# A change to a kernel

A Trainium2 kernel in raw Bass for eight cores. Each change is traced through the code before it is run; then its result is given, and at the end why.

## The inputs

From the reference program:

~~~python
kernel_name = 'mk_sandwich_d1_jaxref_1024_bd904d'
def setup_inputs(seed: int = 0):
    np.random.seed(seed)
    _w = jnp.asarray
    def _L0_attn_setup():
        import jax, jax.numpy as jnp
        import numpy as np
        B, N, E = (2, 2048, 1024)
        H, D = (16, 64)
        BASE = 10000.0
        EPS = 1e-05
        def _lrpe(x, offset=0):
            x = jax.nn.silu(x)
            b, n, h, d = x.shape
            inv_freq = BASE ** (-(jnp.arange(d // 2, dtype=jnp.float32) * 2.0) / d)
            pos = jnp.arange(n, dtype=jnp.float32) + offset
            ang = pos[:, None] * inv_freq[None, :]
            cos = jnp.cos(ang)[None, :, None, :].astype(x.dtype)
            sin = jnp.sin(ang)[None, :, None, :].astype(x.dtype)
            x1, x2 = (x[..., :d // 2], x[..., d // 2:])
            return jnp.concatenate([x1 * cos - x2 * sin, x1 * sin + x2 * cos], axis=-1)
        key = jax.random.key(seed)
        ks = jax.random.split(key, 8)
        std = 0.02
        return {'x': jax.random.normal(ks[0], (B, N, E), dtype=jnp.float32), 'Wq': jax.random.normal(ks[1], (E, E), dtype=jnp.float32) * std, 'Wk': jax.random.normal(ks[2], (E, E), dtype=jnp.float32) * std, 'Wv': jax.random.normal(ks[3], (E, E), dtype=jnp.float32) * std, 'Wo': jax.random.normal(ks[4], (E, E), dtype=jnp.float32) * std, 'Wg1': jax.random.normal(ks[5], (E, D), dtype=jnp.float32) * std, 'Wg2': jax.random.normal(ks[6], (D, E), dtype=jnp.float32) * std, 'gamma': jnp.ones((E,), dtype=jnp.float32), 'beta': jnp.zeros((E,), dtype=jnp.float32)}
    _L0_attn_in = _L0_attn_setup()
    def _L0_ffn_setup():
        import jax, jax.numpy as jnp
        import numpy as np
        B, F, D, H, E, K = (4, 2048, 1024, 2048, 8, 2)
        key = jax.random.key(seed)
        ks = jax.random.split(key, 9)
        sc = lambda k, shape, fan_in: jax.random.normal(k, shape, jnp.float32) * fan_in ** (-0.5)
        return {'x': jax.random.normal(ks[0], (B, F, D), jnp.float32), 'rw1': sc(ks[1], (D, D), D), 'rb1': jnp.zeros((D,), jnp.float32), 'rw2': sc(ks[2], (D, E), D), 'rb2': jnp.zeros((E,), jnp.float32), 'ew1': sc(ks[3], (E, D, H), D), 'eb1': jnp.zeros((E, H), jnp.float32), 'ew2': sc(ks[4], (E, H, D), H), 'eb2': jnp.zeros((E, D), jnp.float32)}
    _L0_ffn_in = _L0_ffn_setup()
    _d = {
        "L0_attn_x": _L0_attn_in["x"],
        "L0_attn_Wq": _L0_attn_in["Wq"],
        "L0_attn_Wk": _L0_attn_in["Wk"],
        "L0_attn_Wv": _L0_attn_in["Wv"],
        "L0_attn_Wo": _L0_attn_in["Wo"],
        "L0_attn_Wg1": _L0_attn_in["Wg1"],
        "L0_attn_Wg2": _L0_attn_in["Wg2"],
        "L0_attn_gamma": _L0_attn_in["gamma"],
        "L0_attn_beta": _L0_attn_in["beta"],
        "L0_ffn_rw1": _L0_ffn_in["rw1"],
        "L0_ffn_rb1": _L0_ffn_in["rb1"],
        "L0_ffn_rw2": _L0_ffn_in["rw2"],
        "L0_ffn_rb2": _L0_ffn_in["rb2"],
        "L0_ffn_ew1": _L0_ffn_in["ew1"],
        "L0_ffn_eb1": _L0_ffn_in["eb1"],
        "L0_ffn_ew2": _L0_ffn_in["ew2"],
        "L0_ffn_eb2": _L0_ffn_in["eb2"],
    }
    _x0 = _d["L0_attn_x"]
    _d["L0_attn_x"] = jax.random.normal(jax.random.fold_in(jax.random.key(seed), 1), (8, 4096, 1024), dtype=_x0.dtype)
    del _x0
    return _d
~~~

## The kernel

This version passes the check below. Parts that the changes do not touch are left out, as marked.

~~~python
import numpy as np
import ml_dtypes
from contextlib import ExitStack
import concourse.bass as bass
import concourse.mybir as mybir
from concourse.bass_utils import run_bass_kernel_spmd
F32 = mybir.dt.float32
BF16 = mybir.dt.bfloat16
U32 = mybir.dt.uint32
AF = mybir.ActivationFunctionType
ALU = mybir.AluOpType
AX = mybir.AxisListType
NB, NTOK, E = 8, 4096, 1024
H, D = 16, 64
C = 128
NCH = NTOK // C
KT = E // 128
NEXP, DH = 8, 2048
KT2 = DH // 128
EPS = 1e-5
RBASE = 10000.0
UNIT = 128
TB = 2 * UNIT
NPAIR, NSINGLE = 32, 7
NBLK = NPAIR + NSINGLE
NEVEN = 20
FIRST1 = 25
NCOL = 2 * NEVEN
NPAD = TB
NROW = NEXP * NTOK + NBLK * TB
NIT = NCH + 3
GROUPS = [(4 * g, 4) for g in range(7)] + [(28, 3), (31, 1)]
NG = len(GROUPS)
NX = 7
NT = 3
NL = 8
NY = 12
SKIP = 4096
# ... lines 39 to 51 left out
class Steps:
    def __init__(self, eng, sem):
        self.eng, self.sem, self.n = eng, sem, 0
    def done(self, inst):
        inst.then_inc(self.sem, 1)
        self.n += 1
    def wait(self):
        self.eng.wait_ge(self.sem, self.n)
def transpose_order():
    uses = [("ln", 0)]
    for i in range(NIT):
        for kind, c in (("t", i - 3), ("o", i - 2), ("ln", i + 1), ("q", i), ("k", i)):
            if 0 <= c < NCH and (kind, c) != ("ln", 0):
                uses.append((kind, c))
    return {use: n + 1 for n, use in enumerate(uses)}
def group_of(c):
    return next(g for g, (first, n) in enumerate(GROUPS) if first <= c < first + n)
def r1_tiles(i):
    if i < 6:
        return None, ()
    if i >= NCH:
        return 6 + i - NCH, range(4 if i == NCH else 0, KT)
    m = (i - 6) % 4 * 2
    return (i - 6) // 4, (m, m + 1)
def logits_group(i):
    if i > NCH:
        return 6 + i - NCH - 1
    return (i - 10) // 4 if i >= 10 and (i - 10) % 4 == 0 else None
def ranks_group(i):
    return (i - 11) // 4 if i >= 11 and (i - 11) % 4 == 0 and i < NCH else None
def ranks_late(i):
    return 6 + i - NCH - 1 if i > NCH else None
def count(n, buffers):
    return len(range(n, NCH, buffers))
def halves(b):
    return (1,) if b >= FIRST1 and b % 2 == 1 else (0, 1)
def upto(b):
    return sum(len(halves(n)) for n in range(b))
def nth(b, j):
    return upto(b) + halves(b).index(j) + 1
def pairs_upto(b):
    return sum(len(halves(n)) == 2 for n in range(b))
def user_of(b, j):
    return b - 1 if j in halves(b - 1) else b - 2
def sums_of(b, j):
    return j if len(halves(b)) == 2 else 0
def same_parity(b):
    return sum(len(halves(n)) for n in range(b % 2, b + 1, 2))
TR = transpose_order()
def build():
    nc = bass.Bass("TRN2", target_bir_lowering=False)
    dt = nc.dram_tensor
    x = dt("x", [NTOK, E], F32, kind="ExternalInput")
    Wq = dt("Wq", [E, E], F32, kind="ExternalInput")
    Wk = dt("Wk", [E, E], F32, kind="ExternalInput")
    Wv = dt("Wv", [E, E], F32, kind="ExternalInput")
    Wo = dt("Wo", [E, E], F32, kind="ExternalInput")
    Wg1 = dt("Wg1", [E, D], F32, kind="ExternalInput")
    Wg2 = dt("Wg2", [D, E], F32, kind="ExternalInput")
    gamma_fm = dt("gamma_fm", [128, KT], F32, kind="ExternalInput")
    beta_fm = dt("beta_fm", [128, KT], F32, kind="ExternalInput")
    rw1 = dt("rw1", [E, E], F32, kind="ExternalInput")
    rb1_fm = dt("rb1_fm", [128, KT], F32, kind="ExternalInput")
    rw2 = dt("rw2", [E, NEXP], F32, kind="ExternalInput")
    rb2_b = dt("rb2_b", [128, NEXP], F32, kind="ExternalInput")
    ew1 = dt("ew1", [NEXP * 128, KT * DH], F32, kind="ExternalInput")
    eb1_rows = dt("eb1_rows", [NEXP * 128, KT2], F32, kind="ExternalInput")
    ew2 = dt("ew2", [NEXP * 128, KT2 * E], F32, kind="ExternalInput")
    eb2 = dt("eb2", [NEXP, E], F32, kind="ExternalInput")
    cosr = dt("cosr", [C, NCH * 32], F32, kind="ExternalInput")
    sinr = dt("sinr", [C, NCH * 32], F32, kind="ExternalInput")
    triu_in = dt("triu", [C, C], F32, kind="ExternalInput")
    ltri_in = dt("ltri", [C, C], F32, kind="ExternalInput")
    ident_in = dt("ident", [C, C], F32, kind="ExternalInput")
    out = dt("out", [NTOK, E], F32, kind="ExternalOutput")
    x1s = dt("x1s", [NTOK, E], F32, kind="Internal")
    ts_ = dt("ts", [NTOK + NPAD, E], BF16, kind="Internal")
    ys = dt("ys", [NTOK + NPAD, E], F32, kind="Internal")
    slots = dt("slots", [NROW, 3], F32, kind="Internal")
    w1s = dt("w1s", [NEXP * 128, KT * DH], BF16, kind="Internal")
    w2s = dt("w2s", [NEXP * 128, KT2 * E], BF16, kind="Internal")
    with ExitStack() as ctx:
        def sb(name, shape, d):
            return ctx.enter_context(nc.sbuf_tensor(name, shape, d))
        def ps(name, shape, d):
            return ctx.enter_context(nc.psum_tensor(name, shape, d))
        def sem(name):
            return ctx.enter_context(nc.semaphore(name))
        half = KT * DH
        wA = sb("wA", [128, 2 * half], BF16)
        wB = sb("wB", [128, 2 * half], BF16)
        w1b = [wA[:, 0:half], wB[:, 0:half]]
        w2b = [wA[:, half:2 * half], wB[:, half:2 * half]]
        def square(w, n):
            return w[:, n * KT * E:(n + 1) * KT * E].rearrange("p (k n) -> p k n", k=KT)
# ... lines 147 to 154 left out
        def carver():
            taken = [0]
            def take(n, d=BF16):
                o, m = taken[0], n * (2 if d == F32 else 1)
                taken[0] = o + m
                v = scr[:, o:o + m]
                return v.bitcast(F32) if d == F32 else v
            return take
# ... lines 163 to 184 left out
        used = [0]
        def temp(n, d=F32):
            o = used[0]
            m = n if d == F32 else n // 2
            used[0] = o + m
            return room[:, o:o + m] if d == F32 else room[:, o:o + m].bitcast(d)
        cmp = temp(NEXP * 32, BF16).rearrange("p (x i) -> p x i", x=NEXP)
        nn = temp(2 * NEXP).rearrange("p (a x) -> p a x", a=2)
        Sn = temp(NEXP)
        cum = temp(2 * NEXP).rearrange("p (a x) -> p a x", a=2)
        wgt = temp(2 * NEXP).rearrange("p (a x) -> p a x", a=2)
        m1, qq = temp(1), temp(1)
        G = temp(2 * NCOL * 8, BF16).rearrange("p (a c x) -> p a c x", a=2, x=8)
        Gn = temp(2 * NCOL * 8, BF16).rearrange("p (a c x) -> p a c x", a=2, x=8)
        es = temp(2 * NCOL).rearrange("p (a c) -> p a c", a=2)
        ss = temp(2 * NCOL).rearrange("p (a c) -> p a c", a=2)
        isS, bey, ee, vv, tt, same, wf = [temp(NCOL) for _ in range(7)]
        fS = temp(8)
        take = carver()
        xg = [take(2 * E).rearrange("p (a n) -> p a n", a=2) for _ in range(2)]
        xT = [take(KT * TB).rearrange("p (k t) -> p k t", k=KT) for _ in range(2)]
        hT = take(KT2 * TB).rearrange("p (k t) -> p k t", k=KT2)
        yo = take(2 * E, F32).rearrange("p (a n) -> p a n", a=2)
        eb2b = [take(E, F32) for _ in range(2)]
        x1x = take(5 * E, F32).rearrange("p (a n) -> p a n", a=5)
        take = carver()
# ... lines 211 to 213 left out
        def x1_of(c):
            if c < 24:
                return x1h[c // 8][:, c % 8, :], c // 8
            return (x1x[:, c - 24, :], 3) if c < 29 else (x1l[:, c - 29, :], 4)
# ... lines 218 to 254 left out
        rR = sb("rR", [128, NCOL], F32)
        oS = sb("oS", [128, 8], F32)
        pcol = sb("pcol", [128, 1], F32)
        ones8 = sb("ones8", [128, NEXP], F32)
        lidx = sb("lidx", [128, NCOL], U32)
        lidx1 = sb("lidx1", [128, 8], U32)
        eidx = sb("eidx", [128, NCOL], U32)
        bidx = sb("bidx", [128, NCOL], U32)
        widx = sb("widx", [128, NCOL], U32)
        lst = [sb(f"lst{i}", [128, 2, 3], F32) for i in range(NL)]
        eb1b = [sb(f"eb1b{i}", [128, KT2], F32) for i in range(4)]
        init = og[:, 0:768].rearrange("p (i c) -> p i c", c=3)
        zero = sb("zero", [128, E // 2], F32)
        zpad = rt
        pa = ps("pa", [128, 1024], F32)
        pb = ps("pb", [128, 1024], F32)
        pc = ps("pc", [128, 1024], F32)
        pT = ps("pT", [128, KT, C], BF16)
        pS = ps("pS", [128, 512], F32)
# ... lines 274 to 280 left out
        id_in, rw_in = sem("id_in"), sem("rw_in")
        misc_in = sem("misc_in")
        tab_in = sem("tab_in")
        x_in = [sem(f"x_in{n}") for n in range(NX)]
        x1_out = [sem(f"x1_out{n}") for n in range(NX)]
        t_out = [sem(f"t_out{n}") for n in range(NT)]
        y_zero = sem("y_zero")
        cast0_out = [sem("cast0_out0"), sem("cast0_out1")]
        cast_out = sem("cast_out")
        list_out, pad_out = sem("list_out"), sem("pad_out")
        slot_out = sem("slot_out")
        g_init, v_init = sem("g_init"), sem("v_init")
        v_step, g_step = sem("v_step"), sem("g_step")
        mv_done = [sem(f"mv_done{n}") for n in range(4)]
        rs_done = [sem(f"rs_done{n}") for n in range(4)]
        ln1_done, oln_done, t_done = sem("ln1_done"), sem("oln_done"), sem("t_done")
        tr_mm, tr_ev = sem("tr_mm"), sem("tr_ev")
        q_mm, k_mm, v_mm, g1_mm, g2_mm = [sem(n) for n in ("q_mm", "k_mm", "v_mm", "g1_mm", "g2_mm")]
        q_silu, k_silu, v_ev, g1_ev, th_done = [sem(n) for n in (
# ... lines 300 to 317 left out
        w1_in = [sem("w1_in0"), sem("w1_in1")]
        w2_in = [sem("w2_in0"), sem("w2_in1")]
        w1_pre, w2_pre = sem("w1_pre"), sem("w2_pre")
# ... lines 321 to 329 left out
        def prog_sync(e):
# ... lines 331 to 349 left out
            e.dma_start(ts_[NTOK:NTOK + NPAD, :].rearrange("(p a) n -> p (a n)", a=2), zb
                        ).then_inc(pad_out, 16)
            for a in range(2):
                e.dma_start(ys[NTOK + a * 128:NTOK + (a + 1) * 128, :], zpad).then_inc(pad_out, 16)
            e.wait_ge(v_init, 3)
            e.wait_ge(wv_in, 16)
            for c in range(4, NX):
                e.dma_start(xb[c], x[c * C:(c + 1) * C, :]).then_inc(x_in[c], 16)
            for i in range(NIT):
                c = i - 3
                if c >= 0:
                    e.wait_ge(t_done, c + 1)
                    e.dma_start(ts_[c * C:(c + 1) * C, :], tb[c % NT]).then_inc(t_out[c % NT], 16)
                c = i - 2
                if 0 <= c < NCH:
# ... lines 365 to 375 left out
                if i == NCH:
                    e.wait_ge(cast0_out[0], 16)
                    e.wait_ge(k_mm, NCH)
                    e.dma_start(w1b[0], w1s[0:128, :]).then_inc(w1_pre, 16)
                if i == NIT - 1:
                    e.wait_ge(cast0_out[1], 16)
                    e.wait_ge(v_mm, NCH)
                    e.wait_ge(ao_mm, NCH)
                    e.dma_start(w2b[0], w2s[0:128, :]).then_inc(w2_pre, 16)
            for n in range(NX):
                e.wait_ge(x1_out[n], 16 * count(n, NX))
            x1v = x1s[:, :].rearrange("(c p) n -> p c n", p=C)
            e.wait_ge(h_mm, KT2 * (NBLK - 1))
            e.dma_start(x1x, x1v[:, 24:29, :]).then_inc(x1_in[3], 16)
            e.dma_start(x1h[0], x1v[:, 0:8, :]).then_inc(x1_in[0], 16)
            e.wait_ge(o_mm, upto(NBLK - 1))
            e.dma_start(x1h[1], x1v[:, 8:16, :]).then_inc(x1_in[1], 16)
            e.wait_ge(h_mm, KT2 * NBLK)
            e.dma_start(x1h[2], x1v[:, 16:24, :]).then_inc(x1_in[2], 16)
            e.wait_ge(y_add[0], 16 * NBLK)
# ... lines 396 to 403 left out
        def prog_gpsimd(e):
            def load(dst, src, signal):
                e.dma_start(dst, src[:, :].rearrange("(k p) n -> p k n", p=128)
                            ).then_inc(signal, 16)
            e.dma_start(identbf[:, :], ident_in[:, :]).then_inc(id_in, 16)
            load(Wq_bf, Wq, wq_in)
# ... lines 410 to 418 left out
            def rstd(kind, n, eps, nmr):
                e.wait_ge(mv_done[kind], n)
                step.done(e.tensor_scalar(ve[:, kind, 1:2], mv[:, kind, 1:2], eps, None, ALU.add))
                step.done(e.tensor_scalar(ve[:, kind, 0:1], mv[:, kind, 0:1], -1.0, None, ALU.mult))
                step.wait()
                step.done(e.tensor_tensor(rs[:, kind, 0:1], ve[:, kind, 1:2], mhalf[:, :], ALU.pow))
                step.wait()
                e.tensor_tensor(nmr, ve[:, kind, 0:1], rs[:, kind, 0:1], ALU.mult
                                ).then_inc(rs_done[kind], 1)
            step.done(e.memset(mhalf[:, :], -0.5))
            step.wait()
            rstd(X, 1, EPS, rs[:, X, 1:2])
            iu = init.bitcast(U32)
# ... lines 432 to 458 left out
            def scatter(c):
                g = group_of(c)
                if c == 0:
                    e.wait_ge(list_out, 32)
                    e.wait_ge(g_init, 17)
                if c == GROUPS[g][0]:
                    e.wait_ge(ridx_done, g + 1)
                    e.wait_ge(pay_done, g + 1)
                for k in range(2):
                    e.indirect_dma_start(
                        slots[:, :], bass.IndirectOffsetOnAxis(ridx[:, c, k:k + 1], 0),
                        pay[:, c, k, :], None).then_inc(slot_out, 16)
            for i in range(NIT):
                if i + 1 < NCH:
                    e.wait_ge(ln1_done, i + 1)
                    rstd(X, i + 2, EPS, rs[:, X, 1:2])
                if i % 2 == 0 and i < 4 * NEXP:
                    n = i // 4
                    rows = slice(n * 128, (n + 1) * 128)
                    signal = cast_out if n else cast0_out[i // 2 % 2]
                    if i % 4 == 0:
                        e.dma_start(w1s[rows, :], ew1[rows, :], max_dma_last_dim=8192
                                    ).then_inc(signal, 16)
                    else:
                        e.dma_start(w2s[rows, :], ew2[rows, :], max_dma_last_dim=8192
                                    ).then_inc(signal, 16)
                if 12 <= i < NCH:
                    scatter(i - 12)
                elif i in (NCH, NCH + 1):
                    for n in range(2):
                        scatter(20 + 2 * (i - NCH) + n)
                elif i == NIT - 1:
                    for c in range(24, 28):
                        scatter(c)
                c = i
# ... lines 494 to 520 left out
            for q in range(NCH // 2):
# ... lines 522 to 526 left out
                step.done(e.tensor_scalar(ve[:, k, 0], mv[:, k, 0], -1.0, None, ALU.mult))
                step.wait()
                step.done(e.tensor_tensor(rs[:, k, 0], ve[:, k, 1],
                                          mhalf[:, :].to_broadcast([128, 2]), ALU.pow))
                step.wait()
                step.done(e.tensor_tensor(ve[:, k, 0], ve[:, k, 0], rs[:, k, 0], ALU.mult))
                step.wait()
                e.tensor_tensor(rs[:, k, 1], ve[:, k, 0], nm3[:, 2 * q:2 * q + 2], ALU.add
                                ).then_inc(frs_done, 1)
        def blocks_gpsimd(e):
            last_row, last_token = e.to_reg(NEXP * 128 - 1), e.to_reg(NTOK + NPAD - 1)
            last_expert = e.to_reg(NEXP - 1)
            def list_in(b):
                if len(halves(b)) == 2:
                    e.indirect_dma_start(
                        lst[b % NL][:, :, :].rearrange("p a c -> p (a c)"), None,
                        slots[:, :].rearrange("(r a) c -> r (a c)", a=2),
                        bass.IndirectOffsetOnAxis(lidx[:, b:b + 1], 0)).then_inc(lst_in[b % NL], 16)
                else:
                    n = (b - FIRST1) // 2
                    e.indirect_dma_start(
                        lst[b % NL][:, 1, :], None, slots[:, :],
                        bass.IndirectOffsetOnAxis(lidx1[:, n:n + 1], 0)).then_inc(lst_in[b % NL], 16)
            def tokens_in(b):
                e.wait_ge(lst_in[b % NL], 16 * (b // NL + 1))
                ids = lst[b % NL][:, :, :].bitcast(U32)
                for j in halves(b):
                    e.indirect_dma_start(
                        xg[b % 2][:, j, :], None, ts_[:, :],
                        bass.IndirectOffsetOnAxis(ids[:, j, 0:1], 0)).then_inc(xg_in[b % 2], 16)
            def bias1_in(b):
                e.indirect_dma_start(
                    eb1b[b % 4][:, :], None, eb1_rows[:, :],
                    bass.IndirectOffsetOnAxis(eidx[:, b:b + 1], 0)).then_inc(eb1_in[b % 4], 16)
            def bias2_in(b):
                e.indirect_dma_start(
                    eb2b[b % 2], None, eb2[:, :],
                    bass.IndirectOffsetOnAxis(bidx[:, b:b + 1], 0),
                    bounds_check=last_expert, oob_is_err=False).then_inc(eb2_in[b % 2], 16)
            def weights_in(b, dst, table, signal):
                e.indirect_dma_start(
                    dst[b % 2], None, table[:, :],
                    bass.IndirectOffsetOnAxis(widx[:, b:b + 1], 0),
                    bounds_check=last_row, oob_is_err=False).then_inc(signal[b % 2], 16)
            e.wait_ge(table_done, 1)
            e.wait_ge(slot_out, 16 * 2 * NCH)
            for b in range(4):
                list_in(b)
            for b in range(2):
                bias1_in(b)
            e.wait_ge(pad_out, 48)
            for n in range(NT):
                e.wait_ge(t_out[n], 16 * count(n, NT))
            tokens_in(0)
            e.wait_ge(cast_out, 16 * 2 * (NEXP - 1))
            e.wait_ge(r1_mm, NG * KT)
            weights_in(1, w1b, w1s, w1_in)
            e.wait_ge(w1_pre, 16)
            weights_in(0, w1b, w1s, w1_in)
            tokens_in(1)
            e.wait_ge(w2_pre, 16)
            weights_in(0, w2b, w2s, w2_in)
            for n in range(NX):
                e.wait_ge(x1_out[n], 16 * count(n, NX))
            e.wait_ge(l_mm, NG)
            weights_in(1, w2b, w2s, w2_in)
            for b in range(2):
                bias2_in(b)
            e.wait_ge(y_zero, 16 * NCH)
            for b in range(NBLK):
                if b + 4 < NBLK:
                    list_in(b + 4)
                if b + 2 < NBLK:
                    if b >= 2:
                        e.wait_ge(h_ev, KT2 * (b - 1))
                    bias1_in(b + 2)
                    e.wait_ge(xt_mm, upto(b + 1))
                    e.wait_ge(base_done, upto(b + 1))
                    tokens_in(b + 2)
                    e.wait_ge(h_mm, KT2 * (b + 1))
                    weights_in(b + 2, w1b, w1s, w1_in)
                if b > 0:
                    e.wait_ge(y_add[0], 16 * b)
                    e.wait_ge(y_add[1], 16 * pairs_upto(b))
                ids = lst[b % NL][:, :, :].bitcast(U32)
                for j in halves(b):
                    n = sums_of(b, j)
                    e.wait_ge(o_ev, nth(b, j))
                    e.indirect_dma_start(
                        ys[:, :], bass.IndirectOffsetOnAxis(ids[:, j, 0:1], 0), yo[:, n, :], None,
                        bounds_check=last_token, compute_op=ALU.add).then_inc(y_add[n], 16)
                if b + 2 < NBLK:
                    weights_in(b + 2, w2b, w2s, w2_in)
                    bias2_in(b + 2)
        def prog_tensor(e):
            def transposes(src, kind, c):
                n = TR[(kind, c)]
                e.wait_ge(tr_ev, n - 1)
                for j in range(KT):
                    t = e.transpose(pT[:, j, :], src[:, j * 128:(j + 1) * 128], identbf[:, :])
                t.then_inc(tr_mm, 1)
            def project(dst, lhs, w, signal):
                for nh in range(2):
                    for k in range(KT):
                        m = e.matmul(dst[:, nh * 512:(nh + 1) * 512], lhs[:, k, :],
                                     w[:, k, nh * 512:(nh + 1) * 512],
                                     start=(k == 0), stop=(k == KT - 1))
                m.then_inc(signal, 1)
            def energies(c, a):
                for j in range(4):
                    tile = 4 * a + j
                    for par in range(2):
                        rows = slice(64 * par, 64 * par + 64)
                        col = par * 512 + j * 128
                        m = e.matmul(pa[:, col:col + 128], kT[rows, tile, :], qT[rows, tile, :],
                                     start=True, stop=True)
                m.then_inc(en_mm, 1)
# ... lines 644 to 651 left out
            for i in range(NIT):
# ... lines 653 to 664 left out
                if g is not None:
                    e.wait_ge(r1_ev, (g + 1) * KT)
                    e.wait_ge(th_done, min(i, NCH))
                    if i > NCH:
                        e.wait_ge(og_done, NCH)
# ... lines 670 to 711 left out
                if 0 <= c < NCH:
                    if c == 0:
                        e.wait_ge(wo_in, 16)
                    e.wait_ge(tr_ev, TR[("o", c)])
                    e.wait_ge(k_silu, min(i + 1, NCH))
                    e.wait_ge(x1_done, c)
                    for nh in range(2):
# ... lines 719 to 737 left out
                if 0 <= c < NCH:
                    e.wait_ge(mask_done, 4 * (c + 1))
                    e.wait_ge(v_ev, min(i + 1, NCH))
                    e.wait_ge(th_done, min(i, NCH))
                    e.wait_ge(sbf_done, 2 * c)
                    for j in range(KT):
# ... lines 744 to 766 left out
                for m in ms:
# ... lines 768 to 770 left out
                    if m % 2 == 0:
                        e.wait_ge(tr_ev, TR[("t", first + n - 1)])
                        e.wait_ge(mask_done, 4 * min(i, NCH))
                    else:
                        e.wait_ge(g1_ev, min(i + 1, NCH))
                    if tiles >= 2:
                        e.wait_ge(r1_ev, tiles - 1)
# ... lines 778 to 804 left out
        def logits(e, g):
            e.wait_ge(l_ev, g)
            for s in range(GROUPS[g][1]):
                for k in range(KT):
                    mm = e.matmul(pl[:, s * NEXP:(s + 1) * NEXP], r1b[:, k, s * C:(s + 1) * C],
                                  rw2_bf[:, k, :], start=(k == 0), stop=(k == KT - 1))
            mm.then_inc(l_mm, 1)
        def ranks(e, g):
# ... lines 813 to 826 left out
            e.matmul(at, ones128[:, :], carry[:, :].unsqueeze(1).to_broadcast([128, n, NEXP]),
                     start=False, stop=True, skip_group_check=True).then_inc(rank_mm, 1)
        def blocks_tensor(e):
            e.wait_ge(x1_done, NCH)
            e.wait_ge(tr_ev, len(TR))
            e.wait_ge(sbf_done, 2 * NCH)
            for b in range(NBLK):
                if b == 0:
                    tokens_t(e, 0)
                    e.wait_ge(table_done, 1)
                if b == 0:
                    e.wait_ge(w1_pre, 16)
                e.wait_ge(w1_in[b % 2], 16 * (b // 2 + 1))
                e.wait_ge(xt_ev, upto(b + 1))
                if b > 0:
                    e.wait_ge(o_ev, nth(user_of(b, 0), 0))
                cols = slice(halves(b)[0] * C, TB)
                for m in range(KT2):
                    n = b * KT2 + m
                    if n >= 4:
                        e.wait_ge(h_ev, n - 3)
                    for k in range(KT):
                        mm = e.matmul(ph[m % 4][:, cols],
                                      w1b[b % 2][:, k * DH + m * 128:k * DH + (m + 1) * 128],
                                      xT[b % 2][:, k, cols], start=(k == 0), stop=(k == KT - 1))
                    mm.then_inc(h_mm, 1)
                if b + 1 < NBLK:
                    tokens_t(e, b + 1)
                if b == 0:
                    e.wait_ge(w2_pre, 16)
                e.wait_ge(w2_in[b % 2], 16 * (b // 2 + 1))
                e.wait_ge(h_ev, KT2 * (b + 1) - 2)
                for j in halves(b):
                    if b > 0 and j == 1:
                        e.wait_ge(o_ev, upto(b))
                    for nh in range(2):
                        for k in range(KT2):
                            if j == halves(b)[0] and nh == 0 and k == KT2 - 2:
                                e.wait_ge(h_ev, KT2 * (b + 1))
                            mm = e.matmul(po[j][:, nh * 512:(nh + 1) * 512],
                                          hT[:, k, j * C:(j + 1) * C],
# ... lines 868 to 870 left out
        def tokens_t(e, b):
            e.wait_ge(xg_in[b % 2], 16 * same_parity(b))
            for j in halves(b):
                if b > 0:
                    e.wait_ge(xt_ev, nth(user_of(b, j), j))
                for k in range(KT):
                    t = e.transpose(pt[j][:, k, :], xg[b % 2][:, j, k * 128:(k + 1) * 128],
                                    identbf[:, :])
                t.then_inc(xt_mm, 1)
        def prog_scalar(e):
            def norm(dst, src, kind, n, signal):
                e.wait_ge(rs_done[kind], n)
                e.activation(dst, src, AF.Identity, bias=rs[:, kind, 1:2], scale=rs[:, kind, 0:1]
                             ).then_inc(signal, 1)
            def evict_t(dst, kind, c):
                e.wait_ge(tr_mm, TR[(kind, c)])
                e.copy(dst, pT[:, :, :]).then_inc(tr_ev, 1)
            e.wait_ge(x_in[0], 16)
            norm(lnb, xb[0], X, 1, ln1_done)
            evict_t(ln1T, "ln", 0)
            tiles = 0
            for i in range(NIT):
                c = i - 3
                if c >= 0:
                    if c >= NT:
                        e.wait_ge(t_out[c % NT], 16 * (c // NT))
                        e.wait_ge(tr_mm, TR[("t", c - NT)])
                    norm(tb[c % NT], xb[c % NX], X1, c + 1, t_done)
                c = i - 2
# ... lines 900 to 1009 left out
        def routed_s(e, g):
            e.wait_ge(dd_done, g + 1)
            e.wait_ge(pay_done, g)
            n = GROUPS[g][1]
            e.activation(dth[:, 0:n], dd[:, 0:n], AF.Tanh, scale=0.5).then_inc(dth_done, 1)
# ... lines 1015 to 1030 left out
        def prog_vector(e):
            step = Steps(e, v_step)
            def then(inst):
                step.done(inst)
                step.wait()
            def stats(src, kind, signal):
                for nh in range(2):
                    step.done(e.bn_stats(st[:, kind, nh, :], src[:, nh * 512:(nh + 1) * 512]))
                step.wait()
                e.bn_aggr(mv[:, kind, :], st[:, kind, :, :].rearrange("p a b -> p (a b)")
                          ).then_inc(signal, 1)
            def masks(c, a):
                e.wait_ge(en_mm, 2 * c + a + 1)
                for par in range(2):
                    e.tensor_tensor(eT[:, a, par, :, :],
                                    pa[:, par * 512:(par + 1) * 512].rearrange(
                                        "p (j t) -> p j t", j=4),
                                    trium[:, :].unsqueeze(1).to_broadcast([128, 4, C]), ALU.mult
                                    ).then_inc(mask_done, 1)
            def logits_ev(g):
                n = GROUPS[g][1]
                e.wait_ge(l_mm, g + 1)
                e.tensor_tensor(lsb[:, 0:n, :], pl[:, 0:n * NEXP].rearrange("p (s x) -> p s x", s=n),
                                rb2_sb[:, :].unsqueeze(1).to_broadcast([128, n, NEXP]), ALU.add
                                ).then_inc(l_ev, 1)
            def choices(g):
# ... lines 1057 to 1060 left out
                for s in range(n):
                    step.done(e.max(mx[:, s, :], lsb[:, s, :]))
                step.wait()
                for s in range(n):
                    step.done(e.max_index(ix[:, s, :], mx[:, s, :], lsb[:, s, :]))
                e.wait_ge(dth_done, g)
                e.tensor_tensor(dd[:, 0:n], mx[:, 0:n, 0], mx[:, 0:n, 1], ALU.subtract
                                ).then_inc(dd_done, 1)
                step.wait()
                then(e.tensor_copy(ixf[:, 0:n, :], ix[:, 0:n, 0:2]))
                for k in range(2):
# ... lines 1072 to 1074 left out
                if g > 0:
                    e.wait_ge(rank_mm, g)
                    step.done(e.tensor_tensor(carry[:, :], carry[:, :], Ms[:, :], ALU.add))
                step.wait()
                e.tensor_tensor(Mb[:, 0:n, :], oh[:, 0, 0:n, :], oh[:, 1, 0:n, :], ALU.add
                                ).then_inc(m_done, 1)
# ... lines 1081 to 1083 left out
            def ranks_ev(g):
                n = GROUPS[g][1]
                e.wait_ge(rank_mm, g + 1)
                e.tensor_tensor(tmp[:, 0:n, :], prk[:, 0:n * NEXP].rearrange("p (s x) -> p s x", s=n),
                                base8[:, 0:n, :], ALU.add).then_inc(rank_ev, 1)
            def places(g):
# ... lines 1090 to 1097 left out
                for k in range(2):
                    step.done(e.tensor_tensor(prod[:, k, 0:n, :], oh[:, k, 0:n, :], tmp[:, 0:n, :],
                                              ALU.mult))
                step.wait()
                for k in range(2):
                    step.done(e.reduce_sum(rf[:, 0:n, k], prod[:, k, 0:n, :], axis=AX.X))
                step.wait()
                e.tensor_copy(ridx[:, cs, :], rf[:, 0:n, :]).then_inc(ridx_done, 1)
            def block_table():
# ... lines 1107 to 1127 left out
                for a in range(2):
                    step.done(e.tensor_tensor(
                        G[:, a, :, 0:7], kk[:, a, :].unsqueeze(2).to_broadcast([128, NCOL, 7]),
                        cum[:, a, 0:7].unsqueeze(1).to_broadcast([128, NCOL, 7]), ALU.is_ge))
                step.wait()
                for a in range(2):
                    step.done(e.reduce_sum(es[:, a, :], G[:, a, :, 0:7], axis=AX.X))
                    step.done(e.tensor_tensor(
                        Gn[:, a, :, 0:7], G[:, a, :, 0:7],
                        wgt[:, a, 0:7].unsqueeze(1).to_broadcast([128, NCOL, 7]), ALU.mult))
                step.wait()
                for a in range(2):
                    step.done(e.reduce_sum(ss[:, a, :], Gn[:, a, :, 0:7], axis=AX.X))
                then(e.tensor_tensor(ee, es[:, 1, :], es[:, 0, :], ALU.subtract))
                step.done(e.tensor_tensor(ee, ee, isS, ALU.mult))
                step.done(e.tensor_tensor(vv, kk[:, 0, :], ss[:, 0, :], ALU.subtract))
                then(e.scalar_tensor_tensor(tt, ss[:, 1, :], nn[:, 1, 0:1], kk[:, 0, :], ALU.add,
                                            ALU.subtract))
                step.done(e.tensor_tensor(ee, ee, es[:, 0, :], ALU.add))
                then(e.tensor_tensor(tt, tt, ss[:, 0, :], ALU.add))
                one = lambda t: t.rearrange("p (i a) -> p a i", a=2)[:, 1, FIRST1 // 2:NEVEN]
                step.done(e.tensor_tensor(tt, tt, isS, ALU.mult))
                step.done(e.tensor_tensor(fS, one(bey), oS[:, :], ALU.subtract))
                step.done(e.tensor_scalar(wf, ee, 128.0, pcol[:, :], ALU.mult, ALU.add))
                step.done(e.tensor_scalar(same[:, 0:1], ee[:, 0:1], 0.0, None, ALU.is_equal))
                step.done(e.memset(same[:, 1:2], 0.0))
                then(e.tensor_tensor(same[:, 2:NCOL], ee[:, 2:NCOL], ee[:, 0:NCOL - 2],
                                     ALU.is_equal))
                step.done(e.tensor_tensor(vv, vv, tt, ALU.add))
                step.done(e.tensor_tensor(fS, fS, one(isS), ALU.mult))
                step.done(e.tensor_copy(eidx[:, :], wf))
                step.done(e.scalar_tensor_tensor(widx[:, :], same, float(SKIP), wf,
                                                 ALU.mult, ALU.add))
                step.done(e.tensor_copy(bidx[:, 0:2], ee[:, 0:2]))
                then(e.scalar_tensor_tensor(bidx[:, 2:NCOL], same[:, 2:NCOL], float(SKIP),
                                            ee[:, 2:NCOL], ALU.mult, ALU.add))
                step.done(e.tensor_tensor(fS, fS, oS[:, :], ALU.add))
                then(e.scalar_tensor_tensor(tt, ee, float(NTOK // TB), vv, ALU.mult, ALU.add))
                step.done(e.tensor_scalar(lidx[:, :], tt, float(TB // 2), pcol[:, :],
                                          ALU.mult, ALU.add))
                then(e.scalar_tensor_tensor(fS, one(tt), 2.0, fS, ALU.mult, ALU.add))
                step.done(e.tensor_scalar(lidx1[:, :], fS, float(UNIT), pcol[:, :],
                                          ALU.mult, ALU.add))
                step.wait()
                e.engine_nop().then_inc(table_done, 1)
            def tokens_ev(b):
                if b >= 2:
                    e.wait_ge(h_mm, KT2 * (b - 1))
                for j in halves(b):
                    e.wait_ge(xt_mm, nth(b, j))
                    e.tensor_copy(xT[b % 2][:, :, j * C:(j + 1) * C], pt[j]).then_inc(xt_ev, 1)
            def blocks():
                for b in range(NBLK):
# ... lines 1181 to 1184 left out
                    for j in halves(b):
# ... lines 1186 to 1188 left out
                        if b > 0:
                            e.wait_ge(y_add[sums_of(b, j)], 16 * (pairs_upto(b) if j and
                                                                  sums_of(b, j) else b))
                        then(e.tensor_scalar(sums, eb2b[b % 2], lst[b % NL][:, j, 1:2], None,
# ... lines 1193 to 1209 left out
            for i in range(NIT):
# ... lines 1211 to 1216 left out
                if c < NCH:
                    if c == 0:
                        e.wait_ge(tab_in, 32)
                        e.wait_ge(pad_out, 48)
                    e.wait_ge(q_silu, c + 1)
                    if c > 0:
# ... lines 1223 to 1280 left out
            e.wait_ge(rank_mm, NG)
            step.wait()
            e.tensor_tensor(carry[:, :], carry[:, :], Ms[:, :], ALU.add).then_inc(m_done, 1)
            block_table()
# ... lines 1285 to 1305 left out
_NC_CACHE = None
def _get_nc():
    global _NC_CACHE
    if _NC_CACHE is None:
        _NC_CACHE = build()
    return _NC_CACHE
def kernel(**inputs):
# ... lines 1313 to 1315 left out
    by_partition = lambda a: f32(a.reshape(NEXP, -1, 128, a.shape[2]).transpose(0, 2, 1, 3)
                                 .reshape(NEXP * 128, -1))
    base = {
        "Wq": g["L0_attn_Wq"], "Wk": g["L0_attn_Wk"], "Wv": g["L0_attn_Wv"],
        "Wo": g["L0_attn_Wo"], "Wg1": g["L0_attn_Wg1"], "Wg2": g["L0_attn_Wg2"],
        "gamma_fm": f32(g["L0_attn_gamma"].reshape(KT, 128).T),
        "beta_fm": f32(g["L0_attn_beta"].reshape(KT, 128).T),
        "rw1": g["L0_ffn_rw1"],
        "rb1_fm": f32(g["L0_ffn_rb1"].reshape(KT, 128).T),
        "rw2": g["L0_ffn_rw2"],
        "rb2_b": f32(np.broadcast_to(g["L0_ffn_rb2"], (128, NEXP))),
        "ew1": by_partition(g["L0_ffn_ew1"]),
        "eb1_rows": f32(g["L0_ffn_eb1"].reshape(NEXP, KT2, 128).transpose(0, 2, 1)
                        .reshape(NEXP * 128, KT2)),
        "ew2": by_partition(g["L0_ffn_ew2"]),
        "eb2": g["L0_ffn_eb2"],
        "cosr": cos_rep, "sinr": sin_rep, "triu": triu, "ident": ident,
        "ltri": np.triu(np.ones((C, C), dtype=np.float32), 1),
    }
    xfull = g["L0_attn_x"]
    in_maps = []
    for b in range(NB):
        m = dict(base)
        m["x"] = np.ascontiguousarray(xfull[b])
# ... lines 1340 to 1346 left out
~~~

## The check

Each version is built for the chip and then run in the instruction-level simulator with its race detector on. The run must end, and the outputs must be finite and agree with the reference within bounds. A version can fail by a data race, a semaphore race, a deadlock, NaN or inf, wrong values, a read of memory that it has not written, or a refusal by the build. The simulator fills memory that was never written with NaN and refuses most reads of bytes that still belong to an earlier tile.

## Change 1, to the kernel above

~~~diff
--- before.py
+++ after.py
@@ -26,6 +26,9 @@
 NEVEN = 20
 FIRST1 = 25
 NCOL = 2 * NEVEN
+NCAST = 6
+NF32 = 16
+PIECE = 16
 NPAD = TB
 NROW = NEXP * NTOK + NBLK * TB
 NIT = NCH + 3
@@ -95,6 +98,8 @@
     return b - 1 if j in halves(b - 1) else b - 2
 def sums_of(b, j):
     return j if len(halves(b)) == 2 else 0
+def fetches(b):
+    return sum(3 if n < NF32 else 1 for n in range(b % 2, b + 1, 2))
 def same_parity(b):
     return sum(len(halves(n)) for n in range(b % 2, b + 1, 2))
 TR = transpose_order()
@@ -114,9 +119,9 @@
     rb1_fm = dt("rb1_fm", [128, KT], F32, kind="ExternalInput")
     rw2 = dt("rw2", [E, NEXP], F32, kind="ExternalInput")
     rb2_b = dt("rb2_b", [128, NEXP], F32, kind="ExternalInput")
-    ew1 = dt("ew1", [NEXP * 128, KT * DH], F32, kind="ExternalInput")
+    ew1 = dt("ew1", [NEXP * 128 * 2, KT * DH // 2], F32, kind="ExternalInput")
     eb1_rows = dt("eb1_rows", [NEXP * 128, KT2], F32, kind="ExternalInput")
-    ew2 = dt("ew2", [NEXP * 128, KT2 * E], F32, kind="ExternalInput")
+    ew2 = dt("ew2", [NEXP * 128 * 2, KT2 * E // 2], F32, kind="ExternalInput")
     eb2 = dt("eb2", [NEXP, E], F32, kind="ExternalInput")
     cosr = dt("cosr", [C, NCH * 32], F32, kind="ExternalInput")
     sinr = dt("sinr", [C, NCH * 32], F32, kind="ExternalInput")
@@ -198,7 +203,7 @@
         Gn = temp(2 * NCOL * 8, BF16).rearrange("p (a c x) -> p a c x", a=2, x=8)
         es = temp(2 * NCOL).rearrange("p (a c) -> p a c", a=2)
         ss = temp(2 * NCOL).rearrange("p (a c) -> p a c", a=2)
-        isS, bey, ee, vv, tt, same, wf = [temp(NCOL) for _ in range(7)]
+        isS, bey, ee, vv, tt, same, wf, raw, skip, wk = [temp(NCOL) for _ in range(10)]
         fS = temp(8)
         take = carver()
         xg = [take(2 * E).rearrange("p (a n) -> p a n", a=2) for _ in range(2)]
@@ -261,6 +266,7 @@
         eidx = sb("eidx", [128, NCOL], U32)
         bidx = sb("bidx", [128, NCOL], U32)
         widx = sb("widx", [128, NCOL], U32)
+        widx32 = sb("widx32", [128, 2, NF32], U32)
         lst = [sb(f"lst{i}", [128, 2, 3], F32) for i in range(NL)]
         eb1b = [sb(f"eb1b{i}", [128, KT2], F32) for i in range(4)]
         init = og[:, 0:768].rearrange("p (i c) -> p i c", c=3)
@@ -287,6 +293,7 @@
         y_zero = sem("y_zero")
         cast0_out = [sem("cast0_out0"), sem("cast0_out1")]
         cast_out = sem("cast_out")
+        late_out = sem("late_out")
         list_out, pad_out = sem("list_out"), sem("pad_out")
         slot_out = sem("slot_out")
         g_init, v_init = sem("g_init"), sem("v_init")
@@ -472,16 +479,13 @@
                 if i + 1 < NCH:
                     e.wait_ge(ln1_done, i + 1)
                     rstd(X, i + 2, EPS, rs[:, X, 1:2])
-                if i % 2 == 0 and i < 4 * NEXP:
-                    n = i // 4
-                    rows = slice(n * 128, (n + 1) * 128)
-                    signal = cast_out if n else cast0_out[i // 2 % 2]
-                    if i % 4 == 0:
-                        e.dma_start(w1s[rows, :], ew1[rows, :], max_dma_last_dim=8192
-                                    ).then_inc(signal, 16)
-                    else:
-                        e.dma_start(w2s[rows, :], ew2[rows, :], max_dma_last_dim=8192
-                                    ).then_inc(signal, 16)
+                for n in range(2 * NCAST):
+                    if n * NCH // (2 * NCAST) == i:
+                        rows = slice(n // 2 * 128, (n // 2 + 1) * 128)
+                        dst, src = ((w1s, ew1), (w2s, ew2))[n % 2]
+                        e.dma_start(dst[rows, :], src[:, :].rearrange("(r q) n -> r (q n)", q=2)[rows, :],
+                                    max_dma_last_dim=8192
+                                    ).then_inc(cast_out if n >= 2 else cast0_out[n], 16)
                 if 12 <= i < NCH:
                     scatter(i - 12)
                 elif i in (NCH, NCH + 1):
@@ -563,33 +567,43 @@
                     eb2b[b % 2], None, eb2[:, :],
                     bass.IndirectOffsetOnAxis(bidx[:, b:b + 1], 0),
                     bounds_check=last_expert, oob_is_err=False).then_inc(eb2_in[b % 2], 16)
-            def weights_in(b, dst, table, signal):
+            late = 2 * (NEXP - NCAST) * 128 // PIECE
+            last_half = e.to_reg(NEXP * 128 * 2 - 1)
+            def weights_in(b, dst, table, source, signal):
                 e.indirect_dma_start(
                     dst[b % 2], None, table[:, :],
                     bass.IndirectOffsetOnAxis(widx[:, b:b + 1], 0),
                     bounds_check=last_row, oob_is_err=False).then_inc(signal[b % 2], 16)
+                if b < NF32:
+                    for q in range(2):
+                        e.indirect_dma_start(
+                            dst[b % 2][:, q * half // 2:(q + 1) * half // 2], None, source[:, :],
+                            bass.IndirectOffsetOnAxis(widx32[:, q, b:b + 1], 0),
+                            bounds_check=last_half, oob_is_err=False).then_inc(signal[b % 2], 16)
             e.wait_ge(table_done, 1)
             e.wait_ge(slot_out, 16 * 2 * NCH)
-            for b in range(4):
+            for b in range(2):
                 list_in(b)
+            for n in range(NT):
+                e.wait_ge(t_out[n], 16 * count(n, NT))
+            e.wait_ge(pad_out, 48)
+            tokens_in(0)
             for b in range(2):
                 bias1_in(b)
-            e.wait_ge(pad_out, 48)
-            for n in range(NT):
-                e.wait_ge(t_out[n], 16 * count(n, NT))
-            tokens_in(0)
-            e.wait_ge(cast_out, 16 * 2 * (NEXP - 1))
+            for b in range(2, 4):
+                list_in(b)
+            e.wait_ge(cast_out, 16 * (2 * NCAST - 2))
+            e.wait_ge(w1_pre, 16)
+            weights_in(0, w1b, w1s, ew1, w1_in)
             e.wait_ge(r1_mm, NG * KT)
-            weights_in(1, w1b, w1s, w1_in)
-            e.wait_ge(w1_pre, 16)
-            weights_in(0, w1b, w1s, w1_in)
+            weights_in(1, w1b, w1s, ew1, w1_in)
             tokens_in(1)
             e.wait_ge(w2_pre, 16)
-            weights_in(0, w2b, w2s, w2_in)
+            weights_in(0, w2b, w2s, ew2, w2_in)
             for n in range(NX):
                 e.wait_ge(x1_out[n], 16 * count(n, NX))
             e.wait_ge(l_mm, NG)
-            weights_in(1, w2b, w2s, w2_in)
+            weights_in(1, w2b, w2s, ew2, w2_in)
             for b in range(2):
                 bias2_in(b)
             e.wait_ge(y_zero, 16 * NCH)
@@ -603,8 +617,10 @@
                     e.wait_ge(xt_mm, upto(b + 1))
                     e.wait_ge(base_done, upto(b + 1))
                     tokens_in(b + 2)
+                    if b + 2 == NF32:
+                        e.wait_ge(late_out, 16 * late)
                     e.wait_ge(h_mm, KT2 * (b + 1))
-                    weights_in(b + 2, w1b, w1s, w1_in)
+                    weights_in(b + 2, w1b, w1s, ew1, w1_in)
                 if b > 0:
                     e.wait_ge(y_add[0], 16 * b)
                     e.wait_ge(y_add[1], 16 * pairs_upto(b))
@@ -616,8 +632,14 @@
                         ys[:, :], bass.IndirectOffsetOnAxis(ids[:, j, 0:1], 0), yo[:, n, :], None,
                         bounds_check=last_token, compute_op=ALU.add).then_inc(y_add[n], 16)
                 if b + 2 < NBLK:
-                    weights_in(b + 2, w2b, w2s, w2_in)
+                    weights_in(b + 2, w2b, w2s, ew2, w2_in)
                     bias2_in(b + 2)
+                for n in range(3 * b, min(3 * b + 3, late)):
+                    m, r = n * PIECE // 128, (NCAST * 128 + n // 16 * 128 + n % 8 * PIECE)
+                    rows = slice(r, r + PIECE)
+                    dst, src = ((w1s, ew1), (w2s, ew2))[m % 2]
+                    e.dma_start(dst[rows, :], src[:, :].rearrange("(r q) n -> r (q n)", q=2)[rows, :],
+                                max_dma_last_dim=8192).then_inc(late_out, 16)
         def prog_tensor(e):
             def transposes(src, kind, c):
                 n = TR[(kind, c)]
@@ -836,7 +858,7 @@
                     e.wait_ge(table_done, 1)
                 if b == 0:
                     e.wait_ge(w1_pre, 16)
-                e.wait_ge(w1_in[b % 2], 16 * (b // 2 + 1))
+                e.wait_ge(w1_in[b % 2], 16 * fetches(b))
                 e.wait_ge(xt_ev, upto(b + 1))
                 if b > 0:
                     e.wait_ge(o_ev, nth(user_of(b, 0), 0))
@@ -854,7 +876,7 @@
                     tokens_t(e, b + 1)
                 if b == 0:
                     e.wait_ge(w2_pre, 16)
-                e.wait_ge(w2_in[b % 2], 16 * (b // 2 + 1))
+                e.wait_ge(w2_in[b % 2], 16 * fetches(b))
                 e.wait_ge(h_ev, KT2 * (b + 1) - 2)
                 for j in halves(b):
                     if b > 0 and j == 1:
@@ -1148,6 +1170,7 @@
                 one = lambda t: t.rearrange("p (i a) -> p a i", a=2)[:, 1, FIRST1 // 2:NEVEN]
                 step.done(e.tensor_tensor(tt, tt, isS, ALU.mult))
                 step.done(e.tensor_tensor(fS, one(bey), oS[:, :], ALU.subtract))
+                step.done(e.tensor_scalar(raw, ee, NCAST - 0.5, None, ALU.is_ge))
                 step.done(e.tensor_scalar(wf, ee, 128.0, pcol[:, :], ALU.mult, ALU.add))
                 step.done(e.tensor_scalar(same[:, 0:1], ee[:, 0:1], 0.0, None, ALU.is_equal))
                 step.done(e.memset(same[:, 1:2], 0.0))
@@ -1156,8 +1179,19 @@
                 step.done(e.tensor_tensor(vv, vv, tt, ALU.add))
                 step.done(e.tensor_tensor(fS, fS, one(isS), ALU.mult))
                 step.done(e.tensor_copy(eidx[:, :], wf))
-                step.done(e.scalar_tensor_tensor(widx[:, :], same, float(SKIP), wf,
-                                                 ALU.mult, ALU.add))
+                step.done(e.tensor_copy(skip[:, 0:NCOL], same))
+                step.wait()
+                step.done(e.tensor_tensor(skip[:, 0:NF32], same[:, 0:NF32], raw[:, 0:NF32], ALU.max))
+                step.wait()
+                then(e.scalar_tensor_tensor(widx[:, :], skip, float(SKIP), wf,
+                                            ALU.mult, ALU.add))
+                then(e.tensor_tensor(skip[:, 0:NF32], same[:, 0:NF32], skip[:, 0:NF32],
+                                     ALU.subtract))
+                then(e.scalar_tensor_tensor(wk[:, 0:NF32], skip[:, 0:NF32], float(SKIP),
+                                            wf[:, 0:NF32], ALU.mult, ALU.add))
+                for q in range(2):
+                    step.done(e.tensor_scalar(widx32[:, q, :], wk[:, 0:NF32], 2.0,
+                                              2.0 * SKIP + q, ALU.mult, ALU.add))
                 step.done(e.tensor_copy(bidx[:, 0:2], ee[:, 0:2]))
                 then(e.scalar_tensor_tensor(bidx[:, 2:NCOL], same[:, 2:NCOL], float(SKIP),
                                             ee[:, 2:NCOL], ALU.mult, ALU.add))
@@ -1324,10 +1358,10 @@
         "rb1_fm": f32(g["L0_ffn_rb1"].reshape(KT, 128).T),
         "rw2": g["L0_ffn_rw2"],
         "rb2_b": f32(np.broadcast_to(g["L0_ffn_rb2"], (128, NEXP))),
-        "ew1": by_partition(g["L0_ffn_ew1"]),
+        "ew1": by_partition(g["L0_ffn_ew1"]).reshape(NEXP * 128 * 2, -1),
         "eb1_rows": f32(g["L0_ffn_eb1"].reshape(NEXP, KT2, 128).transpose(0, 2, 1)
                         .reshape(NEXP * 128, KT2)),
-        "ew2": by_partition(g["L0_ffn_ew2"]),
+        "ew2": by_partition(g["L0_ffn_ew2"]).reshape(NEXP * 128 * 2, -1),
         "eb2": g["L0_ffn_eb2"],
         "cosr": cos_rep, "sinr": sin_rep, "triu": triu, "ident": ident,
         "ltri": np.triu(np.ones((C, C), dtype=np.float32), 1),
~~~

### Trace

1. The diff, in order.
 - Constants: `NCAST=6`, `NF32=16`, `PIECE=16`. New helper `fetches(b)`.
 - DRAM `ew1`/`ew2` become [2048, 8192]. The host reshapes them to match.
 - Three more temps, `raw, skip, wk`, of `NCOL` each. SBUF `widx32` [128,2,16] U32. Semaphore `late_out`.
 - The cast loop in `prog_gpsimd` covers experts 0 to 5.
 - `weights_in` issues one bf16 gather, plus two fp32 half gathers for b < 16.
 - The GpSimd prologue is reordered and waits on `cast_out` for 160.
 - In the block loop: a `late_out` wait at b+2 == 16, and three late cast pieces per block.
 - TensorE waits on `w1_in`/`w2_in` use `fetches(b)`.
 - The vector table computes `raw`, `skip`, `widx`, `wk` and `widx32`.

2. Early casts. `n * NCH // (2 * NCAST) == i` with NCH = 32 puts n = 0, 1, 2, 11 at i = 0, 2, 5, 29, so all twelve are issued inside the loop. n = 0 writes w1s rows 0:128 on `cast0_out[0]`, and n = 1 writes w2s rows 0:128 on `cast0_out[1]`, which are the two semaphores sync waits on before its preloads. n = 2..11 gives ten increments of 16, which is 160 = `16 * (2 * NCAST - 2)`. The wait is therefore for the full total, the form the Trainium skill's DMA page requires.

3. Source view. `"(r q) n -> r (q n)"` with q = 2 merges adjacent rows of 8192 into 16384, the old row. The host reshape of a contiguous [1024, 16384] array makes row 2r+q half q of row r. F32 to BF16 casting is issued from GpSimd, which that DMA page permits there only.

4. Late pieces. `late = 2*2*128//16 = 32`.
 - n = 0: m = 0, r = 768, w1s. n = 8: m = 1, r = 768, w2s.
 - n = 16: m = 2, r = 896, w1s. n = 31: m = 3, r = 896+112 = 1008, w2s rows 1008:1024.
 - Each set of eight covers 128 rows of one table, so experts 6 and 7 are complete.
 - Blocks 0..9 issue 30 pieces, block 10 issues n = 30, 31, later blocks none.
 - The wait for 512 is at b = 14, after all were issued, so it cannot starve. It stands before `weights_in(16, w1b, ...)`, and the w2 gather for 16 follows on the same engine.

5. Index arithmetic, with same = s and raw = w. `skip = max(s, w)` for the first 16 columns and s beyond.
 - s=0, w=0: widx = wf, in range. The second skip is 0, wk = wf, widx32 = 2wf+8192+q > 2047, dropped.
 - s=0, w=1: widx = wf+4096 > 1023, dropped. The second skip is -1, wk = wf-4096, widx32 = 2wf+q, the right half row, at most 2047.
 - s=1, either w: widx dropped; the second skip is 0, widx32 dropped. The buffer keeps the weights of b-2.
 - Block 0 with expert 0 has s = 1 and uses the preload. Column 16 onwards follows s; block 14's buffer holds its expert by either route, so s stays true across the boundary.
 All values are small integers, exact in fp32, and no negative value reaches a U32 output.

6. Vector hazards. `ee` is final before the earlier `then(tt ...)`, so `raw` reads settled data. `raw`, `wf` and all of `same` are covered by the wait in `then(same[:, 2:NCOL] ...)`. The full copy into `skip` is waited on before the max overwrites columns 0:16, and that max is waited on before `widx`. `then` separates `widx`, the in-place subtraction and `wk`. `widx32` reads `wk` after its wait, and the next `then` and the last `step.wait()` precede `table_done`. Could GpSimd read `widx32` early? `e.wait_ge(table_done, 1)` closes that.

7. Temps grow by 120 fp32 columns (480 bytes) within `room`, and the printed temps then total 1394 words. The size of `room` is in left-out lines, so that total cannot be compared. `widx32` adds 128 bytes per partition.

8. Semaphore counts. `fetches(0)=3`, `fetches(2)=6`, `fetches(14)=24`, `fetches(16)=25`; odd blocks likewise, `fetches(15)=24`, `fetches(17)=25`. Three DMAs share one semaphore; can a wait be met by a later block's increments? `weights_in(b+2, w1b, ...)` comes after `e.wait_ge(h_mm, KT2 * (b + 1))`, hence after TensorE passed its wait for b. The w2 gathers come after `o_ev` for every half of b. Every wait is on the full sum then issued.

9. Prologue. `weights_in(0, w1b, ...)` now precedes the `r1_mm` wait. Is wA's first half free? The sync preload writes the same `w1b[0]` after `k_mm` reaches NCH, and GpSimd waits for `w1_pre`, so the region was already reusable without `r1_mm`. `weights_in(1, w1b, ...)` still follows `r1_mm` and `cast_out`, and now `w1_pre` too. `tokens_in(0)` still follows both `t_out` and `pad_out`, and waits on `lst_in`; block 0's list was issued. Lists 2 and 3 and the biases move later but are still issued before use. No moved wait depends on a later GpSimd instruction: `w1_pre` needs `cast0_out[0]`, issued at i = 0.

10. Do a block's three gathers write one buffer unordered? The full gather and the half gathers share `dst[b % 2]`, and the skill says DMAs on one queue are not ordered. By step 5 at most one route is in range on every partition, since `ee` is one expert per block; the others move no bytes. Only a detector counting dropped rows as accesses would object.

11. Late pieces write w1s/w2s rows 768:1024 while gathers for blocks below 16 read those tables. `skip` drops the bf16 route for experts 6 and 7, so bytes touched are rows below 768 only. The passing kernel issues scatters into `slots[:, :]` with nothing between them and both halves' adds into `ys`, consistent with accesses judged by the rows indexed or leniently on that queue. That supports steps 10 and 11 for DRAM, less firmly for SBUF.

12. Shapes. The half destination is 8192 bf16 columns, matching a source row of 8192. `half` = 16384 fits both weight kinds. The bounds register 2047 matches the table. Whether an indirect gather may cast is not stated separately beyond casting belonging to GpSimd.

13. Forecast: no fault follows from the printed lines. The riskiest access is the overlapping gather set beside late casts, closed by `skip`/`widx32` bounds and by `e.wait_ge(late_out, 16 * late)`. The remaining doubt is a race report on dropped rows, or the unseen space in `room`. A pass is expected.

Verdict before the run: it passes the check (chance of passing: 70 in 100).

### Result

The version failed with a data race.

~~~text
RaceCondition: Single-core race (core 0)
WRITE(wA) without proper synchronization with prior op WRITE(wA) that updates w1_in0 to 16, but this WRITE only waited on w1_in0 >= 0. Both are SDMA packets (numbered per (queue, engine) ring, over the whole run, in the order their producers registered them): prior is packets on SWDGE queue 0 (qPoolDynamic) engines 0,1,2,3,4,5,6,7,8,9,10,11,12,13,14,15 (#94 on engine 0); current is packets on SWDGE queue 0 (qPoolDynamic) engines 0,1,2,3,4,5,6,7,8,9,10,11,12,13,14,15 (#95 on engine 0): same ring (engine 0), but no packet from #94 up to (not including) #95 carries DMB or WB, and a bit on the lat [cut]
Prior Instruction I-1950 :  PL DMACopy out=[dt.bfloat16@wA_set:[[32768, 128], [1, 16384]]] in=[dt.bfloat16@w1s_set:[[16384, 1024], [1, 16384]], dt.uint32@widx_set:[[40, 128], [1, 1]], R[Pool_val_1023_1917]] queue=qPoolDynamic mode=Copy oob_is_err=False cce_op=AluOpType.bypass single_packet=False ant_dge_precooked=False  update:S[w1_in0]+=16
Current Instruction I-1951 :  PL DMACopy out=[dt.bfloat16@wA_set:[[32768, 128], [1, 8192]]] in=[dt.float32@ew1_set:[[8192, 2048], [1, 8192]], dt.uint32@widx32_set:[[32, 128], [1, 1]], R[Pool_val_2047_1923]] queue=qPoolDynamic mode=Copy oob_is_err=False cce_op=AluOpType.bypass single_packet=False ant_dge_precooked=False  update:S[w1_in0]+=16
~~~

## Trying a fix

Step 10 of the trace raised this pair: I-1950, the `w1s` gather, and I-1951, the first `ew1` half gather, both write `wA`, and the latter waited only for `w1_in0 >= 0`. The `if b < NF32` lines set it off, for `w2b` too. A wait for `16 * (fetches(b) - 2)` on `signal[b % 2]` before the halves, which are disjoint, orders both tables.

~~~diff
--- before.py
+++ after.py
@@ -576,4 +576,5 @@
                     bounds_check=last_row, oob_is_err=False).then_inc(signal[b % 2], 16)
                 if b < NF32:
+                    e.wait_ge(signal[b % 2], 16 * (fetches(b) - 2))
                     for q in range(2):
                         e.indirect_dma_start(
~~~

For b = 0 the wait is for 16 and for b = 2 for 64: all earlier fetches of that parity plus this block's bf16 gather. The half gathers increment only after it, so neither this wait nor TensorE's full count is blurred. The awaited gathers are already issued, so no deadlock follows. The remaining risk is step 11: late casts into `w1s` and `w2s` beside gathers, should the detector judge whole tables. Chance of passing: 72 in 100.

The patched version passed the check.

The run confirms the wait in `weights_in` for both tables, though it was not run on a chip. It cures the reported fault with real completion order and keeps both routes. It gives up the overlap of the full gather with the half gathers, and Pool's later instructions wait too. The late casts beside whole-table gathers, the forecast's doubt, drew no report in this run; no other place to mend shows.

## Why change 1 failed

The deciding rule is on the Trainium skill's DMA page: sharing an engine or a queue does not order a later DMA's write after an earlier DMA's write, and the completion semaphore does. Before the change each block had one gather per weight buffer, and the next gather into that buffer came two blocks later, behind `h_mm` or `o_ev`, so no two writers met. The checker evidently judged the printed SBUF destinations, since by step 5 at most one route has rows in range.

If a dropped row moves no bytes, the values should not collide on a chip (not run); harm is likely absent but not settled. In that case the added wait protects no data and serves only the check.

The trace in hindsight. Step 10 asked the right question, cited the right rule, and then closed it with "the others move no bytes"; its last sentence names the exception, a detector that counts dropped rows, and that is what the run showed. Step 11 supported this by analogy with the `slots` scatters and the `ys` adds. That is no evidence about SBUF, and for `ys` it reaches only the two halves of one block: between blocks stand `e.wait_ge(y_add[0], 16 * b)` and `e.wait_ge(y_add[1], 16 * pairs_upto(b))`. Its conclusion for the late casts into DRAM agrees with the passing run, where they still run beside gathers for blocks below 16 whose source is the whole table. Step 13 named the right risk but called it closed by bounds, and by a `late_out` wait that does not order a block's own gathers; the doubt that it left open, a race report on dropped rows, came true, while the space in `room` drew no complaint in the patched version. Step 8 recounts correctly, but covers the TensorE waits and the reuse by later blocks, not the order of one block's writes. The index arithmetic of step 5 stands.

To carry over. When a change lets several indirect DMAs fill one SBUF buffer and relies on out-of-range indices to make all but one idle, look for a semaphore wait between them: the race detector here judged the destinations as written, and one queue gives no order between writes.
